# # Moving the scaled messages of the softmax scan from SBUF into a four-deep PSUM rotation

A Trainium2 kernel in raw Bass, reviewed for correctness before it was run.

## The reference

~~~python
import numpy as np
import jax
import jax.numpy as jnp
def _softmax(x, axis=-1):
    return jax.nn.softmax(x, axis=axis)
def _gelu(x):
    return jax.nn.gelu(x, approximate=True)
def _silu(x):
    return jax.nn.silu(x)
def _sigmoid(x):
    return jax.nn.sigmoid(x)
def _layernorm(x, axis=-1, eps=1e-05):
    m = jnp.mean(x, axis=axis, keepdims=True)
    v = jnp.var(x, axis=axis, keepdims=True)
    return (x - m) / jnp.sqrt(v + eps)
def _scatter_add(tgt, idx, src, axis=0):
    return tgt.at[idx].add(src)
def _segment_sum(src, seg, n):
    return jax.ops.segment_sum(src, seg, n)
kernel_name = 'mk_gnn_resnorm_d1_gnn_r32_bbb970'
def setup_inputs(seed: int=0):
    np.random.seed(seed)
    _w = jnp.asarray
    def _rec_inputs():
        import jax
        import jax.numpy as jnp
        _gk = jax.random.key(seed)
        x = -0.000202 + 1 * jax.random.normal(jax.random.fold_in(_gk, 1), (3125, 64), jnp.float32)
        _s = jax.random.randint(jax.random.fold_in(_gk, 2), (50000,), 0, 3125, jnp.int32)
        _d = jax.random.randint(jax.random.fold_in(_gk, 3), (50000,), 0, 3125, jnp.int32)
        _loop = jnp.arange(3125, dtype=jnp.int32)
        src = jnp.concatenate([_s, _d, _loop])
        dst = jnp.concatenate([_d, _s, _loop])
        _o = jnp.argsort(dst, stable=True)
        src = src[_o]
        dst = dst[_o]
        edge_attr_64 = -5.16925e-05 + 1.00005 * jax.random.normal(jax.random.fold_in(_gk, 11), (103125, 64), jnp.float32)
        return (x, src, dst, edge_attr_64)
    x, src, dst, edge_attr_64 = _rec_inputs()
    def _L0_gnn_setup():
        import jax, jax.numpy as jnp
        import numpy as np
        N = 3125
        E = 50000
        C = 64
        H = 64
        L = 4
        EPS_MSG = 1e-07
        LN_EPS = 1e-05
        def _layernorm(x, g, b):
            mu = jnp.mean(x, axis=-1, keepdims=True)
            var = jnp.mean(jnp.square(x - mu), axis=-1, keepdims=True)
            return (x - mu) * jax.lax.rsqrt(var + LN_EPS) * g + b
        def _genconv(h, edge_attr, src, dst, w1, b1, g1, bb1, w2, b2, t):
            msg = jax.nn.relu(h[src] + edge_attr) + EPS_MSG
            m = msg * t
            seg_max = jax.lax.stop_gradient(jax.ops.segment_max(m, dst, num_segments=N))
            ex = jnp.exp(m - seg_max[dst])
            denom = jax.ops.segment_sum(ex, dst, num_segments=N)
            alpha = ex / (denom[dst] + 1e-16)
            agg = jax.ops.segment_sum(msg * alpha, dst, num_segments=N)
            out = h + agg
            z = jax.nn.relu(_layernorm(out @ w1 + b1, g1, bb1))
            return z @ w2 + b2
        key = jax.random.key(seed)
        ks = jax.random.split(key, 16)
        s = 0.05
        return {'x': jax.random.normal(ks[0], (N, C), jnp.float32), 'edge_index': jax.random.randint(ks[1], (2, E), 0, N, jnp.int32), 'edge_attr': jax.random.normal(ks[2], (E, C), jnp.float32), 'enc_node_w': jax.random.normal(ks[3], (C, H), jnp.float32) * s, 'enc_node_b': jnp.zeros((H,), jnp.float32), 'enc_edge_w': jax.random.normal(ks[4], (C, H), jnp.float32) * s, 'enc_edge_b': jnp.zeros((H,), jnp.float32), 'ln_g': jnp.ones((L, H), jnp.float32), 'ln_b': jnp.zeros((L, H), jnp.float32), 'mlp1_w': jax.random.normal(ks[5], (L, H, 2 * H), jnp.float32) * s, 'mlp1_b': jnp.zeros((L, 2 * H), jnp.float32), 'mlp_ln_g': jnp.ones((L, 2 * H), jnp.float32), 'mlp_ln_b': jnp.zeros((L, 2 * H), jnp.float32), 'mlp2_w': jax.random.normal(ks[6], (L, 2 * H, H), jnp.float32) * s, 'mlp2_b': jnp.zeros((L, H), jnp.float32), 't': jnp.ones((L,), jnp.float32)}
    _L0_gnn_all = _L0_gnn_setup()
    _L0_gnn_in = {k: v for k, v in _L0_gnn_all.items() if k in ('enc_node_w', 'enc_node_b', 'enc_edge_w', 'enc_edge_b', 'ln_g', 'ln_b', 'mlp1_w', 'mlp1_b', 'mlp_ln_g', 'mlp_ln_b', 'mlp2_w', 'mlp2_b', 't')}
    del _L0_gnn_all
    return {'x': x, 'src': src, 'dst': dst, 'edge_attr_64': edge_attr_64, 'L0_gnn_enc_node_w': _L0_gnn_in['enc_node_w'], 'L0_gnn_enc_node_b': _L0_gnn_in['enc_node_b'], 'L0_gnn_enc_edge_w': _L0_gnn_in['enc_edge_w'], 'L0_gnn_enc_edge_b': _L0_gnn_in['enc_edge_b'], 'L0_gnn_ln_g': _L0_gnn_in['ln_g'], 'L0_gnn_ln_b': _L0_gnn_in['ln_b'], 'L0_gnn_mlp1_w': _L0_gnn_in['mlp1_w'], 'L0_gnn_mlp1_b': _L0_gnn_in['mlp1_b'], 'L0_gnn_mlp_ln_g': _L0_gnn_in['mlp_ln_g'], 'L0_gnn_mlp_ln_b': _L0_gnn_in['mlp_ln_b'], 'L0_gnn_mlp2_w': _L0_gnn_in['mlp2_w'], 'L0_gnn_mlp2_b': _L0_gnn_in['mlp2_b'], 'L0_gnn_t': _L0_gnn_in['t']}
def reference(x, src, dst, edge_attr_64, L0_gnn_enc_node_w, L0_gnn_enc_node_b, L0_gnn_enc_edge_w, L0_gnn_enc_edge_b, L0_gnn_ln_g, L0_gnn_ln_b, L0_gnn_mlp1_w, L0_gnn_mlp1_b, L0_gnn_mlp_ln_g, L0_gnn_mlp_ln_b, L0_gnn_mlp2_w, L0_gnn_mlp2_b, L0_gnn_t):
    import jax
    import jax.numpy as jnp
    def _L0_gnn_ref(x, edge_index, edge_attr, enc_node_w, enc_node_b, enc_edge_w, enc_edge_b, ln_g, ln_b, mlp1_w, mlp1_b, mlp_ln_g, mlp_ln_b, mlp2_w, mlp2_b, t):
        import jax, jax.numpy as jnp
        import numpy as np
        N = 3125
        E = 50000
        C = 64
        H = 64
        L = 4
        EPS_MSG = 1e-07
        LN_EPS = 1e-05
        def _layernorm(x, g, b):
            mu = jnp.mean(x, axis=-1, keepdims=True)
            var = jnp.mean(jnp.square(x - mu), axis=-1, keepdims=True)
            return (x - mu) * jax.lax.rsqrt(var + LN_EPS) * g + b
        def _genconv(h, edge_attr, src, dst, w1, b1, g1, bb1, w2, b2, t):
            msg = jax.nn.relu(h[src] + edge_attr) + EPS_MSG
            m = msg * t
            seg_max = jax.lax.stop_gradient(jax.ops.segment_max(m, dst, num_segments=N))
            ex = jnp.exp(m - seg_max[dst])
            denom = jax.ops.segment_sum(ex, dst, num_segments=N)
            alpha = ex / (denom[dst] + 1e-16)
            agg = jax.ops.segment_sum(msg * alpha, dst, num_segments=N)
            out = h + agg
            z = jax.nn.relu(_layernorm(out @ w1 + b1, g1, bb1))
            return z @ w2 + b2
        src, dst = (edge_index[0], edge_index[1])
        h = x @ enc_node_w + enc_node_b
        e = edge_attr @ enc_edge_w + enc_edge_b
        h = _genconv(h, e, src, dst, mlp1_w[0], mlp1_b[0], mlp_ln_g[0], mlp_ln_b[0], mlp2_w[0], mlp2_b[0], t[0])
        for i in range(1, L):
            z = jax.nn.relu(_layernorm(h, ln_g[i], ln_b[i]))
            h = h + _genconv(z, e, src, dst, mlp1_w[i], mlp1_b[i], mlp_ln_g[i], mlp_ln_b[i], mlp2_w[i], mlp2_b[i], t[i])
        return jax.nn.relu(_layernorm(h, ln_g[0], ln_b[0]))
    edge_index = jnp.stack([src, dst])
    x = _layernorm(x + _L0_gnn_ref(x, edge_index, edge_attr_64, L0_gnn_enc_node_w, L0_gnn_enc_node_b, L0_gnn_enc_edge_w, L0_gnn_enc_edge_b, L0_gnn_ln_g, L0_gnn_ln_b, L0_gnn_mlp1_w, L0_gnn_mlp1_b, L0_gnn_mlp_ln_g, L0_gnn_mlp_ln_b, L0_gnn_mlp2_w, L0_gnn_mlp2_b, L0_gnn_t), axis=-1)
    return x
_drawn_inputs = setup_inputs
def setup_inputs(seed=0):
    import zlib
    import numpy as np
    out = dict(_drawn_inputs(seed))
    spreads = {'L0_gnn_enc_node_b': (0.0, 0.1),
     'L0_gnn_enc_edge_b': (0.0, 0.1),
     'L0_gnn_ln_g': (1.0, 0.2),
     'L0_gnn_ln_b': (0.0, 0.1),
     'L0_gnn_mlp1_b': (0.0, 0.1),
     'L0_gnn_mlp_ln_g': (1.0, 0.2),
     'L0_gnn_mlp_ln_b': (0.0, 0.1),
     'L0_gnn_mlp2_b': (0.0, 0.1),
     'L0_gnn_t': (1.0, 0.6)}
    factors = {}
    for name, (base, spread) in spreads.items():
        noise = np.random.default_rng([zlib.crc32(name.encode()), seed]).standard_normal(out[name].shape)
        drawn = base * np.exp(spread * noise) if base else spread * noise
        out[name] = jnp.asarray(drawn.astype(out[name].dtype))
    for name, factor in factors.items():
        out[name] = (out[name] * factor).astype(out[name].dtype)
    return out
~~~

## The kernel before

This version passed the check below.

Parts that the change does not touch are left out, as marked.

~~~python
import concourse.bass as bass
from concourse import mybir
from contextlib import ExitStack
P = 128
F = 64
HID = 128
LAYERS = 4
NODES = 3125
EDGES = 103125
NT = -(-NODES // P)
NP_ROWS = NT * P
HALVES = 2
CH = 1024
KT = CH // P
BANK = 512
SLOTS = 3
XS = 3
SQ = 32
NSQ = CH // SQ
FB = F // SQ
NSTORE = P // SQ
EA = -(-EDGES // HALVES)
EB = EDGES - EA
COLS = -(-EA // BANK) * BANK
NCH = -(-COLS // CH)
ROWS = P // HALVES
RC = COLS // ROWS
SKIP = (COLS - EA) // P
BOUNDARY_ROW = NCH * CH * HALVES
ZERO_ROW = BOUNDARY_ROW + 1
TABLE_ROWS = BOUNDARY_ROW + 2
EPS_MSG = 1e-7
LN_EPS = 1e-5
BIG = 1.5e38
FAR = 1 << 20
GROUPS = [(0, 4), (4, 4), (8, 4), (12, 4), (16, 4), (20, 3), (23, 2)]
NG = len(GROUPS)
TG = 4
H0_GROUPS = [(0, 7), (7, 7), (14, 7), (21, 4)]
KEY_SLOTS = 3
KEEP_CHUNKS = 2
KEEP_SLOTS = 2
NKEEP = -(-NCH // KEEP_CHUNKS)
GB = 5
PIECES_1H = NT // GB
SPLIT = 2
PARTS = [(0, SPLIT), (SPLIT, PIECES_1H)]
CHOSEN = [c for c in range(NCH) if c % 2 == 1 and 3 <= c <= 49]
NB1H = len(CHOSEN)
PART_SCALE = [2.0 ** 14, 2.0 ** 13, 2.0 ** 11, 2.0 ** 7, 2.0 ** -1]
BANK_COLS = HALVES * BANK
SUB = NB1H * BANK_COLS // P
# ... lines 53 to 67 left out
GATHERS_BEFORE = [[0] for _ in range(SLOTS)]
# ... lines 69 to 72 left out
def gnn_kernel(nc, x_nodes, x_t, dst_stream, src_tiles, src_banks, attr_t, enc_node_w, enc_node_b, enc_edge_w, enc_edge_b,
# ... lines 74 to 77 left out
    ALU, ACT, AX = mybir.AluOpType, mybir.ActivationFunctionType, mybir.AxisListType
# ... lines 79 to 83 left out
    with ExitStack() as ctx:
        def sb(name, shape, dt=f32):
            return ctx.enter_context(nc.sbuf_tensor(name, shape, dt))
        def slots(name, n, shape, dt=f32):
            return [sb(f"{name}{s}", shape, dt) for s in range(n)]
        def sem(name):
            return ctx.enter_context(nc.semaphore(name))
        def sems(name, n):
            return [sem(f"{name}{s}") for s in range(n)]
        ident = sb("ident", [P, P])
        ones = sb("ones", [P, P])
        eps_col = sb("eps_col", [P, 1])
        enc_edge2 = sb("enc_edge2", [P, P])
# ... lines 97 to 107 left out
        lnb = sb("lnb", [P, LAYERS, F])
        tcol = sb("tcol", [P, LAYERS])
        keep8 = slots("keep", KEEP_SLOTS, [P, KEEP_CHUNKS * CH], u8)
        one_hot = sb("one_hot", [P, PIECES_1H, GB, BANK_COLS], fp8)
        z_parts = sb("z_parts", [P, NT, 3, F], bf16)
        scale_of = sb("scale_of", [P, NT])
        bit_words = sb("bit_words", [P, GB], i32)
        idx = sb("idx", [P, NCH * KT * HALVES], i32)
        attr = slots("attr", SLOTS, [P, CH])
        gath = slots("gath", SLOTS, [P, KT * HALVES * F])
        msg = slots("msg", SLOTS, [P, CH])
        decay = slots("decay", SLOTS, [P, CH])
        peak = slots("peak", SLOTS, [P, CH + 1])
        state_all = sb("state_all", [P, 2, 2, CH])
        state = [state_all[:, s] for s in range(2)]
        rows_all = sb("rows_all", [P, 2, NSQ, 2, SQ])
        rows = [rows_all[:, s] for s in range(2)]
        below = state_all[:, :, :, :].rearrange("p a b c -> p (a b c)")[:, 0:NT * P].rearrange("p (t r) -> p t r", r=P)
        xT = rows_all[:, :, :, :, :].rearrange("p s b q j -> p (s b q j)")[0:F + 1, 0:NP_ROWS]
        ends = sb("ends", [1, 3 * P])
        ends_max = sb("ends_max", [1, F])
        ends_shift = sb("ends_shift", [1, P])
# ... lines 130 to 144 left out
        BW = BANK_COLS // 4
# ... lines 146 to 148 left out
        lane_mask = shared[:, (PIECES_1H + 1 + GB) * BW:(PIECES_1H + 2 + GB) * BW]
        node_in = slots("node_in", 2, [P, TG, F])
        inT = slots("inT", 2, [F + 1, TG * P])
        sq1 = [gath[1][:, s * TG * HID:(s + 1) * TG * HID].rearrange("p (t e) -> p t e", e=HID) for s in range(2)]
        sq2 = slots("sq2", 2, [P, TG, F])
# ... lines 154 to 162 left out
        key_rows = [agg_flat[:, (1 + i) % KEY_SLOTS * RC:((1 + i) % KEY_SLOTS + 1) * RC] for i in range(KEY_SLOTS)]
        dnow = msg[0][:, 0:RC].bitcast(i32)
        dbef = msg[1][:, 0:RC].bitcast(i32)
        keepc = msg[2][:, 0:RC // 4].bitcast(u8)
        scratch = state_all[:, :, :, :].rearrange("p a b c -> p (a b c)")
        src_i, lane_i32, blk_i = (scratch[:, n * SUB:(n + 1) * SUB].bitcast(i32) for n in (0, 1, 2))
# ... lines 169 to 180 left out
        query = sb("query", [P, NT])
        diag = sb("diag", [P, P])
        nbelow = sb("nbelow", [P, NT, HALVES])
        row_f = sb("row_f", [P, NT])
        row_i = sb("row_i", [P, NT], i32)
        cnt_le = sb("cnt_le", [P, NT])
        cnt_eq = sb("cnt_eq", [P, NT])
        in_b = sb("in_b", [P, NT])
        pos_f = sb("pos_f", [P, NT])
        to_end = sb("to_end", [P, NT])
        pos_i = sb("pos_i", [P, NT], i32)
        X = [ctx.enter_context(nc.psum_tensor(f"X{s}", [P, CH], f32)) for s in range(XS)]
        pt = [ctx.enter_context(nc.psum_tensor(f"pt{s}", [P, BANK], f32)) for s in range(2)]
        in_bank = [X[0][:, s * BANK:(s + 1) * BANK] for s in range(2)]
        hid_bank = [X[1][:, s * BANK:(s + 1) * BANK] for s in range(2)]
        turn_bank = [X[2][:, s * BANK:(s + 1) * BANK] for s in range(2)]
        conv_bank = [pt[0], pt[1]]
        h0_bank = [in_bank[0], in_bank[1], hid_bank[0], hid_bank[1]]
        settled = sem("settled")
        x_landed, dst_landed, consts_landed, consts_set = sem("x_landed"), sem("dst_landed"), sem("consts_landed"), sem("consts_set")
        params_landed, t_landed, idx_landed, nodes_landed = sem("params_landed"), sem("t_landed"), sem("idx_landed"), sem("nodes_landed")
        pool_set, ident_set, zero_stored = sem("pool_set"), sem("ident_set"), sem("zero_stored")
        keep_ready, keep_stored, keep_landed = sem("keep_ready"), sem("keep_stored"), sems("keep_landed", KEEP_SLOTS)
        banks_landed, bits_steps, bits_ready, bits_stored = sem("banks_landed"), sem("bits_steps"), sem("bits_ready"), sem("bits_stored")
        bits_landed, build_steps, built = sem("bits_landed"), sem("build_steps"), sem("built")
        used, hot_stored, hot_landed = sem("used"), sems("hot_stored", len(PARTS)), sems("hot_landed", len(PARTS))
        split_steps, z_split, attr_used = sem("split_steps"), sem("z_split"), sem("attr_used")
        keys_stored, prep = sem("keys_stored"), sem("prep")
        diag_ready, bounds_ready, h0_ready, h0_copied = sem("diag_ready"), sem("bounds_ready"), sem("h0_ready"), sem("h0_copied")
        rows_found, keys_gathered = sem("rows_found"), sems("keys_gathered", KEY_SLOTS)
        keys_counted, counted_le, pos_ready = sem("keys_counted"), sem("counted_le"), sem("pos_ready")
        centred, weights_ready = sem("centred"), sem("weights_ready")
        z_ready, z_stored = sem("z_ready"), sem("z_stored")
        attr_landed, gathered, stored = sems("attr_landed", SLOTS), sems("gathered", SLOTS), sems("stored", 2)
        x_ready, msg_ready, tm_ready, pen_ready = sem("x_ready"), sem("msg_ready"), sem("tm_ready"), sem("pen_ready")
        run_max, last_max, shifted = sem("run_max"), sem("last_max"), sem("shifted")
        above_ready, exp_ready, below_ready, decay_ready = sem("above_ready"), sem("exp_ready"), sem("below_ready"), sem("decay_ready")
        weighted, den_ready, num_ready = sem("weighted"), sem("den_ready"), sem("num_ready")
        den_turned, rows_ready = sem("den_turned"), sem("rows_ready")
        ends_t, ends_shifted, ends_exped, ends_step = sem("ends_t"), sem("ends_shifted"), sem("ends_exped"), sem("ends_step")
        ends_ready, ends_stored = sem("ends_ready"), sem("ends_stored")
        agg_gathered = sems("agg_gathered", NG)
        nb_ready = sem("nb_ready")
        node_step, in_ready, in_t, in_copied = sem("node_step"), sem("in_ready"), sem("in_t"), sem("in_copied")
        hidden_ready, hidden_sq, var1_ready, sd1_ready = sem("hidden_ready"), sem("hidden_sq"), sem("var1_ready"), sem("sd1_ready")
# ... lines 226 to 228 left out
        fin_ready, out_stored = sem("fin_ready"), sem("out_stored")
        block = ctx.enter_context(nc.Block())
        N_X, N_DST, N_CONST, N_PARAM = 3, 6, 3, 7
        PREP_CHUNKS = range(1, 1 + NT)
        @block.sync
        def _(sp):
# ... lines 235 to 237 left out
            for h in range(HALVES):
                sp.dma_start(dnow[h * ROWS:(h + 1) * ROWS, :], dst_now[h]).then_inc(dst_landed, 16)
                sp.dma_start(dbef[h * ROWS:(h + 1) * ROWS, :], dst_before[h]).then_inc(dst_landed, 16)
                sp.dma_start(last_i[:, h:h + 1], dst_stream[h:h + 1, COLS:COLS + 1].broadcast_to([P, 1])).then_inc(dst_landed, 16)
            sp.dma_start(idx[:, :], src_tiles).then_inc(idx_landed, 16)
            sp.wait_ge(consts_set, 1)
# ... lines 244 to 252 left out
            def load_keep(k):
# ... lines 254 to 259 left out
                for h in range(HALVES):
                    sp.dma_start(keep8[k % KEEP_SLOTS][h * F:(h + 1) * F, 0:n],
                                 keep_stream[h][:, at:at + n].broadcast_to([F, n])).then_inc(keep_landed[k % KEEP_SLOTS], 16)
            def load_bits(n):
                if n == 0:
# ... lines 265 to 268 left out
                sp.dma_start(shared[:, 0:(PIECES_1H + 1) * BW].bitcast(u8).rearrange("p (r c) -> p r c", c=BANK_COLS),
                             bits_dram[:, n * BANK_COLS:(n + 1) * BANK_COLS].unsqueeze(0)
                             .broadcast_to([P, PIECES_1H + 1, BANK_COLS])).then_inc(bits_landed, 16)
            def store_part(n, part):
                a, b = PARTS[part]
# ... lines 274 to 291 left out
            load_keep(0)
            sp.dma_start(tcol[:, :], t_in.broadcast_to([P, LAYERS])).then_inc(t_landed, 16)
            sp.wait_ge(keep_ready, 2)
            sp.dma_start(keys_dram, keys).then_inc(keys_stored, 16)
# ... lines 296 to 305 left out
            sp.dma_start(w2[:, :, :], mlp2_w).then_inc(params_landed, 16)
            sp.dma_start(b2[:, :, :], mlp2_b.broadcast_to([P, LAYERS, F])).then_inc(params_landed, 16)
            sp.dma_start(g1c[:, :], mlp_ln_g).then_inc(params_landed, 16)
            sp.dma_start(b1c[:, :], mlp_ln_b).then_inc(params_landed, 16)
            sp.dma_start(lng[:, :, :], ln_g.broadcast_to([P, LAYERS, F])).then_inc(params_landed, 16)
            sp.dma_start(lnb[:, :, :], ln_b.broadcast_to([P, LAYERS, F])).then_inc(params_landed, 16)
            sp.dma_start(x_sb[:, :, :], x_nodes).then_inc(nodes_landed, 16)
            sp.dma_start(rows_table[ZERO_ROW:ZERO_ROW + 1, :], zero_row[:, :]).then_inc(zero_stored, 16)
# ... lines 314 to 361 left out
        def _(pool):
# ... lines 363 to 382 left out
            for layer in range(LAYERS):
# ... lines 384 to 408 left out
                for i, (t0, n) in enumerate(GROUPS):
                    for t in range(t0, t0 + n):
                        pool.indirect_dma_start(out=agg[:, t, :], out_offset=None, in_=rows_table,
                                                in_offset=bass.IndirectOffsetOnAxis(ap=pos_i[:, t:t + 1], axis=0))\
                            .then_inc(agg_gathered[i], 16)
        @block.tensor
        def _(pe):
            pe.wait_ge(x_landed, 16 * N_X)
            pe.wait_ge(consts_set, 3)
            for i, (t0, n) in enumerate(H0_GROUPS):
                for t in range(t0, t0 + n):
                    last = nc.tensor.matmul(h0_bank[i][:, (t - t0) * F:(t - t0 + 1) * F], xT[:, t * P:(t + 1) * P],
                                            enc_node[:, :], start=True, stop=True)
                last.then_inc(h0_ready, 1)
            pe.wait_ge(diag_ready, 1)
            nc.tensor.matmul(pt[0][:, 0:P], ones[:, :], diag[:, :], start=True, stop=True).then_inc(bounds_ready, 1)
            pe.wait_ge(consts_landed, 16 * N_CONST)
            pe.wait_ge(pool_set, 2)
            pe.wait_ge(h0_copied, len(H0_GROUPS))
            def edge_product(layer, c):
                g = layer * NCH + c
                s = g % SLOTS
                pe.wait_ge(attr_landed[s], 16 * (g // SLOTS + 1))
                if g >= XS:
                    pe.wait_ge(msg_ready, g - XS + 1)
                for b in range(0, width(c), BANK):
                    last = nc.tensor.matmul(X[g % XS][:, b:b + BANK], enc_edge2[:, :], attr[s][:, b:b + BANK],
                                            start=True, stop=False)
                last.then_inc(attr_used, 1)
            def add_by_one_hot(layer, c, part):
                x = X[(layer * NCH + c) % XS]
                n = one_hot_bank(c)
                if part == 0 and n == 0:
                    pe.wait_ge(z_split, layer + 1)
                if layer > 0:
                    pe.wait_ge(hot_landed[part], 16 * ((layer - 1) * NB1H + n + 1))
                for i in range(*PARTS[part]):
                    if layer == 0:
                        pe.wait_ge(built, n * PIECES_1H + i + 1)
                    for k in range(GB):
                        for third in range(3):
                            for h in range(HALVES):
                                last = nc.tensor.matmul(x[h * F:(h + 1) * F, BANK:CH], z_parts[:, i * GB + k, third, :],
                                                        one_hot[:, i, k, h * BANK:(h + 1) * BANK], start=False,
                                                        stop=(i * GB + k == NT - 1 and third == 2))
                    last.then_inc(used, 1)
            def add_rows(layer, c):
                g = layer * NCH + c
                s = g % SLOTS
                pe.wait_ge(gathered[s], 16 * (layer * GATHERS_BEFORE[s][-1] + GATHERS_BEFORE[s][c // SLOTS + 1]))
                for k in range(gathered_tiles(c)):
                    last = nc.tensor.matmul(X[g % XS][:, k * P:(k + 1) * P], gath[s][:, k * P:(k + 1) * P], ident[:, :],
                                            is_transpose=True, start=False, stop=((k + 1) * P % BANK == 0))
                last.then_inc(x_ready, 1)
            def turn_in(q, i, n):
                pe.wait_ge(in_ready, q + 1)
                for k in range(n):
                    last = nc.tensor.transpose(in_bank[q % 2][0:F, k * P:(k + 1) * P], node_in[q % 2][:, k, :], ident[:, :])
                last.then_inc(in_t, 1)
            def hidden(q, i, n, layer):
                pe.wait_ge(in_copied, q + 1)
                for k in range(n):
                    last = nc.tensor.matmul(hid_bank[q % 2][:, k * HID:(k + 1) * HID], inT[q % 2][:, k * P:(k + 1) * P],
                                            w1[:, layer, :], start=True, stop=True)
                last.then_inc(hidden_ready, 1)
            def turn_hid(q, i, n):
                pe.wait_ge(hid_ready, q + 1)
                for k in range(n):
                    last = nc.tensor.transpose(turn_bank[q % 2][:, k * P:(k + 1) * P], hid[q % 2][:, k, :], ident[:, :])
                last.then_inc(hid_t, 1)
            def convolve(q, i, n, layer):
                pe.wait_ge(hid_copied, q + 1)
                for k in range(n):
                    last = nc.tensor.matmul(conv_bank[q % 2][:, k * F:(k + 1) * F], hidT[q % 2][:, k * P:(k + 1) * P],
                                            w2[:, layer, :], start=True, stop=True)
                last.then_inc(conv_ready, 1)
            for layer in range(LAYERS):
                if layer > 0:
                    pe.wait_ge(h_added, layer * NG)
                edge_product(layer, 0)
                edge_product(layer, 1)
                for c in range(NCH):
                    add_rows(layer, c)
                    if one_hot_bank(c + 1) is not None:
                        add_by_one_hot(layer, c + 1, 1)
                    if c + 2 < NCH:
                        edge_product(layer, c + 2)
                    if one_hot_bank(c + 2) is not None:
                        add_by_one_hot(layer, c + 2, 0)
                g = layer * NCH + NCH - 1
                w = width(NCH - 1)
                last_col = [peak[(g + 1) % SLOTS][:, 0:1], state[g % 2][:, 0, w - 1:w], state[g % 2][:, 1, w - 1:w]]
                pe.wait_ge(num_ready, g + 1)
                for n, col in enumerate(last_col):
                    last = nc.tensor.matmul(in_bank[1][0:1, n * P:(n + 1) * P], col, ident[:, :], start=True, stop=True)
                last.then_inc(ends_t, 1)
                if layer == 0:
                    pe.wait_ge(weights_ready, 1)
                for i in range(NG + 1):
                    q = layer * NG + i
                    if i < NG:
# ... lines 510 to 517 left out
        def _(act):
            def penalties(layer, c):
                g = layer * NCH + c
                s = g % SLOTS
                w = width(c)
                k, at = layer * NKEEP + c // KEEP_CHUNKS, c % KEEP_CHUNKS * CH
                act.wait_ge(keep_landed[k % KEEP_SLOTS], 16 * HALVES * (k // KEEP_SLOTS + 1))
                if g >= SLOTS:
                    act.wait_ge(num_ready, g - SLOTS + 1)
                nc.scalar.activation(decay[s][:, 0:w], keep8[k % KEEP_SLOTS][:, at:at + w], ACT.Copy,
                                     scale=BIG, bias=-BIG).then_inc(pen_ready, 1)
            def messages(layer, c):
                g = layer * NCH + c
                s = g % SLOTS
                w = width(c)
                act.wait_ge(x_ready, g + 1)
                if g >= SLOTS:
                    act.wait_ge(num_ready, g - SLOTS + 1)
                nc.scalar.activation(msg[s][:, 0:w], X[g % XS][:, 0:w], ACT.Relu, bias=edge_bias[:, :]).then_inc(msg_ready, 1)
                act.wait_ge(msg_ready, g + 1)
                nc.scalar.activation(peak[s][:, 1:w + 1], msg[s][:, 0:w], ACT.Copy, scale=tcol[:, layer:layer + 1])\
                    .then_inc(tm_ready, 1)
            def exponents(layer, c):
                g = layer * NCH + c
                s = g % SLOTS
                w = width(c)
                a, d = peak[s][:, 0:w], decay[s][:, 0:w]
                act.wait_ge(last_max, g + 1)
                act.wait_ge(shifted, g + 1)
                nc.scalar.activation(a, d, ACT.Relu, scale=-1.0).then_inc(below_ready, 1)
                act.wait_ge(below_ready, g + 1)
                nc.scalar.activation(d, d, ACT.Relu).then_inc(above_ready, 1)
                nc.scalar.activation(a, a, ACT.Exp, scale=-1.0).then_inc(exp_ready, 1)
                act.wait_ge(above_ready, g + 1)
                nc.scalar.activation(d, d, ACT.Exp, scale=-1.0).then_inc(decay_ready, 1)
            def denominators(layer, i):
                t, n = GROUPS[i]
                act.wait_ge(agg_gathered[i], 16 * n * (layer + 1))
                nc.scalar.activation(nb[(layer * NG + i) % 2][:, 0:n, :].rearrange("p t (f j) -> p t f j", f=FB),
                                     agg_parts[:, t:t + n, :, 0, :], ACT.Copy, bias=1e-16)\
                    .then_inc(nb_ready, 1)
            def copy_in(q, n):
                act.wait_ge(in_t, q + 1)
                nc.scalar.activation(inT[q % 2][0:F, 0:n * P], in_bank[q % 2][0:F, 0:n * P], ACT.Copy).then_inc(in_copied, 1)
            def square_hidden(q, n):
                act.wait_ge(hidden_ready, q + 1)
                nc.scalar.activation(sq1[q % 2][:, 0:n, :], hid_bank[q % 2][:, 0:n * HID].rearrange("p (k e) -> p k e", k=n),
                                     ACT.Square).then_inc(hidden_sq, 1)
            def deviation(count, ready, var, sd, n, scale, done):
                act.wait_ge(ready, count)
                nc.scalar.activation(sd[:, 0:n], var[:, 0:n], ACT.Sqrt, bias=eps_col[:, :], scale=scale).then_inc(done, 1)
            def copy_hid(q, n, layer):
                act.wait_ge(hid_t, q + 1)
                nc.scalar.activation(hidT[q % 2][:, 0:n * P], turn_bank[q % 2][:, 0:n * P], ACT.Relu,
                                     bias=b1c[:, layer:layer + 1], scale=g1c[:, layer:layer + 1]).then_inc(hid_copied, 1)
            def square_h(q, t, n):
                act.wait_ge(h_added, q + 1)
                nc.scalar.activation(sq2[q % 2][:, 0:n, :], h_sb[:, t:t + n, :], ACT.Square).then_inc(h_sq, 1)
            def write_z(q, t, n):
                act.wait_ge(zn_ready, q + 1)
                nc.scalar.activation(z_sb[:, t:t + n, :], zn[q % 2][:, 0:n, :], ACT.Relu).then_inc(z_ready, 1)
            def square_y(i, n):
                act.wait_ge(y_ready, i + 1)
                nc.scalar.activation(sq3[i % 2][:, 0:n, :], yn[i % 2][:, 0:n, :], ACT.Square).then_inc(y_sq, 1)
            for i, (t, n) in enumerate(H0_GROUPS):
                act.wait_ge(h0_ready, i + 1)
                nc.scalar.activation(z_sb[:, t:t + n, :], h0_bank[i][:, 0:n * F].rearrange("p (t f) -> p t f", f=F), ACT.Copy)\
                    .then_inc(h0_copied, 1)
            act.wait_ge(consts_landed, 16 * N_CONST)
            act.wait_ge(consts_set, 5)
            for layer in range(LAYERS):
                for c in range(NCH):
                    if c == 0:
                        penalties(layer, 0)
                        if layer == 0:
                            act.wait_ge(t_landed, 16)
                    messages(layer, c)
                    exponents(layer, c)
                    if c < NCH - 1:
                        penalties(layer, c + 1)
                act.wait_ge(ends_shifted, layer + 1)
                nc.scalar.activation(ends_exp[:, :], ends_shift[:, :], ACT.Exp).then_inc(ends_exped, 1)
                if layer == 0:
                    act.wait_ge(params_landed, 16 * N_PARAM)
                denominators(layer, 0)
                for i in range(NG + 3):
# ... lines 604 to 625 left out
        def _(dve):
            v = nc.vector
            class Steps:
                def __init__(self, s, n=0):
                    self.s, self.n = s, n
                def mark(self, ins):
                    self.n += 1
                    ins.then_inc(self.s, 1)
                def wait(self):
                    dve.wait_ge(self.s, self.n)
                def link(self, ins):
                    self.mark(ins)
                    self.wait()
            v.memset(enc_edge2[:, :], 0.0).then_inc(consts_set, 1)
            v.memset(ones[:, :], 1.0).then_inc(consts_set, 1)
            v.memset(xT[F:F + 1, :], 1.0).then_inc(consts_set, 1)
            v.memset(zero_row[:, :], 0.0).then_inc(consts_set, 1)
            v.memset(eps_col[:, :], LN_EPS).then_inc(consts_set, 1)
            p = Steps(prep)
            for k in range(GB):
                p.mark(v.memset(bit_words[:, k:k + 1], 0x01010101 << (2 + k)))
                p.mark(v.memset(scale_of[:, :].rearrange("p (i k) -> p i k", k=GB)[:, :, k:k + 1], PART_SCALE[k]))
            p.mark(v.memset(peak[0][:, 0:1], 0.0))
            p.mark(v.memset(sign[0:ROWS, :], 1.0))
            p.mark(v.memset(inT[0][F:F + 1, :], 1.0))
            p.mark(v.memset(inT[1][F:F + 1, :], 1.0))
            p.link(v.memset(sign[ROWS:P, :], -1.0))
            dve.wait_ge(dst_landed, 16 * N_DST)
            v.tensor_tensor(keepc[:, :], dnow[:, :], dbef[:, :], ALU.is_equal).then_inc(keep_ready, 1)
            v.tensor_scalar(keys, dnow[:, :], sign[:, :], None, ALU.mult).then_inc(keep_ready, 1)
            dve.wait_ge(ident_set, 2)
            dve.wait_ge(keep_ready, 2)
            v.tensor_scalar(diag[:, :], ident[:, :], keys[:, 0:1], None, ALU.mult).then_inc(diag_ready, 1)
            dve.wait_ge(pool_set, 1)
            p.mark(v.tensor_copy(node_f[:, :], node_i[:, :]))
            p.link(v.tensor_copy(last_f[:, :], last_i[:, :]))
            p.link(v.tensor_tensor(pen_same[:, :], last_f[:, 0:1], last_f[:, 1:2], ALU.is_equal))
            p.mark(v.tensor_scalar(pen_same[:, :], pen_same[:, :], BIG, -BIG, ALU.mult, ALU.add))
            p.mark(v.tensor_scalar(at_end[:, :], node_f[:, :], last_f[:, 0:1], None, ALU.is_equal))
            p.link(v.tensor_scalar(in_a[:, :], node_f[:, :], last_f[:, 0:1], None, ALU.is_le))
            p.link(v.tensor_scalar(query[:, :], in_a[:, :], 2.0, -1.0, ALU.mult, ALU.add))
            p.link(v.tensor_tensor(query[:, :], query[:, :], node_f[:, :], ALU.mult))
            dve.wait_ge(bounds_ready, 1)
            p.link(v.tensor_tensor(below, pt[0][:, 0:P].unsqueeze(1).broadcast_to([P, NT, P]),
                                   query[:, :].unsqueeze(2).broadcast_to([P, NT, P]), ALU.is_le))
            p.link(v.tensor_reduce(out=nbelow[:, :, :], in_=below.rearrange("p t (h r) -> p t h r", h=HALVES),
                                   op=ALU.add, axis=AX.X))
            p.link(v.tensor_tensor(row_f[:, :], nbelow[:, :, 0], nbelow[:, :, 1], ALU.subtract))
            p.link(v.tensor_scalar(row_f[:, :], row_f[:, :], float(-ROWS), None, ALU.add))
            p.link(v.tensor_tensor(row_f[:, :], row_f[:, :], in_a[:, :], ALU.mult))
            p.link(v.tensor_tensor(row_f[:, :], row_f[:, :], nbelow[:, :, 1], ALU.add))
            p.link(v.tensor_scalar(row_f[:, :], row_f[:, :], float(ROWS - 1), None, ALU.add))
            v.tensor_copy(row_i[:, :], row_f[:, :]).then_inc(rows_found, 1)
            def turn_state(layer, c, q, done):
                g = layer * NCH + c
                w = width(c)
                v.transpose(rows[g % 2][:, 0:w // SQ, q, :], state[g % 2][:, q, 0:w].rearrange("p (b j) -> p b j", j=SQ))\
                    .then_inc(done, 1)
            def running_max(layer, c):
                g = layer * NCH + c
                s = g % SLOTS
                w = width(c)
                dve.wait_ge(tm_ready, g + 1)
                dve.wait_ge(pen_ready, g + 1)
                if g > 0:
                    dve.wait_ge(last_max, g)
                v.tensor_tensor_scan(out=peak[s][:, 0:w], data0=peak[s][:, 0:w], data1=decay[s][:, 0:w], initial=-BIG,
                                     op0=ALU.max, op1=ALU.add).then_inc(run_max, 1)
                dve.wait_ge(run_max, g + 1)
                if g >= 2:
                    dve.wait_ge(num_ready, g - 1)
                v.tensor_tensor(peak[(g + 1) % SLOTS][:, 0:1], peak[s][:, w - 1:w], peak[s][:, w:w + 1], ALU.max)\
                    .then_inc(last_max, 1)
                v.scalar_tensor_tensor(out=decay[s][:, 0:w], in0=msg[s][:, 0:w], scalar=tcol[:, layer:layer + 1],
                                       in1=peak[s][:, 0:w], op0=ALU.mult, op1=ALU.subtract).then_inc(shifted, 1)
            def denominator_sums(layer, c):
                g = layer * NCH + c
                s = g % SLOTS
                w, before = width(c), width((c - 1) % NCH)
                dve.wait_ge(exp_ready, g + 1)
                dve.wait_ge(decay_ready, g + 1)
                if g >= 2:
                    dve.wait_ge(rows_ready, g - 1)
                v.tensor_tensor_scan(out=state[g % 2][:, 0, 0:w], data0=decay[s][:, 0:w], data1=peak[s][:, 0:w],
                                     initial=state[(g - 1) % 2][:, 0, before - 1:before], op0=ALU.mult, op1=ALU.add).then_inc(den_ready, 1)
                dve.wait_ge(den_ready, g + 1)
                v.tensor_tensor(peak[s][:, 0:w], peak[s][:, 0:w], msg[s][:, 0:w], ALU.mult).then_inc(weighted, 1)
            def numerator_sums(layer, c):
                g = layer * NCH + c
                s = g % SLOTS
                w, before = width(c), width((c - 1) % NCH)
                if g >= 2:
                    dve.wait_ge(stored[g % 2], 16 * NSTORE * (g // 2))
                turn_state(layer, c, 0, den_turned)
                dve.wait_ge(weighted, g + 1)
                if g >= 1:
                    dve.wait_ge(num_ready, g)
                v.tensor_tensor_scan(out=state[g % 2][:, 1, 0:w], data0=decay[s][:, 0:w], data1=peak[s][:, 0:w],
                                     initial=state[(g - 1) % 2][:, 1, before - 1:before], op0=ALU.mult, op1=ALU.add).then_inc(num_ready, 1)
                dve.wait_ge(num_ready, g + 1)
                dve.wait_ge(den_turned, g + 1)
                turn_state(layer, c, 1, rows_ready)
            def softmax_sums(layer, c):
                if c == NCH - 1:
                    numerator_sums(layer, c - 1)
                running_max(layer, c)
                if 0 < c < NCH - 1:
# ... lines 733 to 736 left out
            def split_z(layer):
# ... lines 738 to 742 left out
                d = Steps(split_steps, layer * 4)
                d.link(v.tensor_tensor(z_rest, z_sb[:, :, :], scale_of[:, :].unsqueeze(2).broadcast_to([P, NT, F]), ALU.mult))
                d.link(v.tensor_copy(z_parts[:, :, 0, :], z_rest))
                d.link(v.tensor_tensor(z_rest, z_rest, z_parts[:, :, 0, :], ALU.subtract))
                d.link(v.tensor_copy(z_parts[:, :, 1, :], z_rest))
                v.tensor_tensor(z_parts[:, :, 2, :], z_rest, z_parts[:, :, 1, :], ALU.subtract).then_inc(z_split, 1)
            def find_bits():
                dve.wait_ge(banks_landed, 16)
                d = Steps(bits_steps)
                d.mark(v.tensor_single_scalar(lane_i32, src_i, P - 1, ALU.bitwise_and))
                d.link(v.tensor_single_scalar(blk_i, src_i, P.bit_length() - 1, ALU.arith_shift_right))
                d.mark(v.tensor_copy(bits[:, PIECES_1H, :], lane_i32))
                d.link(v.tensor_copy(blk, blk_i))
                d.link(v.tensor_scalar(five, blk, float(GB), None, ALU.is_ge))
# ... lines 757 to 832 left out
            def merge_ends(layer):
# ... lines 834 to 838 left out
                e.mark(v.tensor_tensor(ends_shift[:, 0:F], ends[:, 0:F], ends_max[:, :], ALU.subtract))
                v.tensor_tensor(ends_shift[:, F:P], ends[:, F:P], ends_max[:, :], ALU.subtract).then_inc(ends_shifted, 1)
                dve.wait_ge(ends_exped, layer + 1)
                e.mark(v.tensor_tensor(ends_w[:, 0, :], ends[:, P:2 * P], ends_exp[:, :], ALU.mult))
# ... lines 843 to 858 left out
            def nodes(layer):
                final = layer == LAYERS - 1
                numerators(layer, 0)
                for i in range(NG + 4 if final else NG + 2):
# ... lines 863 to 881 left out
                    if 2 <= i <= NG + 1:
                        (t2, n2), s2 = GROUPS[i - 2], (q - 2) % 2
                        dve.wait_ge(conv_ready, q - 1)
                        v.tensor_tensor(h_sb[:, t2:t2 + n2, :], h_sb[:, t2:t2 + n2, :],
                                        conv_bank[s2][:, 0:n2 * F].rearrange("p (t f) -> p t f", f=F), ALU.add).then_inc(h_added, 1)
                    if i + 1 < NG:
                        numerators(layer, i + 1)
# ... lines 889 to 945 left out
def kernel(x, src, dst, edge_attr_64, L0_gnn_enc_node_w, L0_gnn_enc_node_b, L0_gnn_enc_edge_w, L0_gnn_enc_edge_b,
# ... lines 947 to 996 left out
    args = [nc.dram_tensor(k, a.shape, mybir.dt.from_np(a.dtype), kind="ExternalInput").ap() for k, a in arrays.items()]
    f32 = mybir.dt.float32
    args.append(nc.dram_tensor("z_table", (NP_ROWS, F), f32).ap())
    args.append(nc.dram_tensor("rows_table", (TABLE_ROWS, 2 * F), f32).ap())
    args.append(nc.dram_tensor("keep_dram", (HALVES, COLS), mybir.dt.uint8).ap())
    args.append(nc.dram_tensor("keys_dram", (P, RC), f32).ap())
    args.append(nc.dram_tensor("bits_dram", (PIECES_1H + 1, NB1H * BANK_COLS), mybir.dt.uint8).ap())
    args.append(nc.dram_tensor("one_hot_dram", (NB1H * P, PIECES_1H, GB, BANK_COLS), mybir.dt.float8e5).ap())
    args.append(nc.dram_tensor("y_out", (NODES, F), f32, kind="ExternalOutput").ap())
# ... lines 1006 to 1009 left out
~~~

## The change

The SBUF buffers `peak` go away. The scaled message is written back over its own PSUM tile, and the shift, exponent and weighting steps work there in place. The running maximum is built in the penalty buffer `decay`, and two small `top` columns carry it between chunks. `pt` is folded into a fourth `X` tile, so PSUM becomes a four-deep rotation, and the relu and exponent steps are reordered so that ScalarE waits less between dependent operations.

~~~diff
--- before.py
+++ after.py
@@ -13,9 +13,9 @@
 CH = 1024
 KT = CH // P
 BANK = 512
 SLOTS = 3
-XS = 3
+XS = 4
 SQ = 32
 NSQ = CH // SQ
 FB = F // SQ
 NSTORE = P // SQ
@@ -116,9 +116,9 @@
         attr = slots("attr", SLOTS, [P, CH])
         gath = slots("gath", SLOTS, [P, KT * HALVES * F])
         msg = slots("msg", SLOTS, [P, CH])
         decay = slots("decay", SLOTS, [P, CH])
-        peak = slots("peak", SLOTS, [P, CH + 1])
+        top = slots("top", 2, [P, 1])
         state_all = sb("state_all", [P, 2, 2, CH])
         state = [state_all[:, s] for s in range(2)]
         rows_all = sb("rows_all", [P, 2, NSQ, 2, SQ])
         rows = [rows_all[:, s] for s in range(2)]
@@ -189,13 +189,12 @@
         pos_f = sb("pos_f", [P, NT])
         to_end = sb("to_end", [P, NT])
         pos_i = sb("pos_i", [P, NT], i32)
         X = [ctx.enter_context(nc.psum_tensor(f"X{s}", [P, CH], f32)) for s in range(XS)]
-        pt = [ctx.enter_context(nc.psum_tensor(f"pt{s}", [P, BANK], f32)) for s in range(2)]
         in_bank = [X[0][:, s * BANK:(s + 1) * BANK] for s in range(2)]
         hid_bank = [X[1][:, s * BANK:(s + 1) * BANK] for s in range(2)]
         turn_bank = [X[2][:, s * BANK:(s + 1) * BANK] for s in range(2)]
-        conv_bank = [pt[0], pt[1]]
+        conv_bank = [X[3][:, s * BANK:(s + 1) * BANK] for s in range(2)]
         h0_bank = [in_bank[0], in_bank[1], hid_bank[0], hid_bank[1]]
         settled = sem("settled")
         x_landed, dst_landed, consts_landed, consts_set = sem("x_landed"), sem("dst_landed"), sem("consts_landed"), sem("consts_set")
         params_landed, t_landed, idx_landed, nodes_landed = sem("params_landed"), sem("t_landed"), sem("idx_landed"), sem("nodes_landed")
@@ -212,9 +211,9 @@
         centred, weights_ready = sem("centred"), sem("weights_ready")
         z_ready, z_stored = sem("z_ready"), sem("z_stored")
         attr_landed, gathered, stored = sems("attr_landed", SLOTS), sems("gathered", SLOTS), sems("stored", 2)
         x_ready, msg_ready, tm_ready, pen_ready = sem("x_ready"), sem("msg_ready"), sem("tm_ready"), sem("pen_ready")
-        run_max, last_max, shifted = sem("run_max"), sem("last_max"), sem("shifted")
+        first_max, run_max, last_max, shifted = sem("first_max"), sem("run_max"), sem("last_max"), sem("shifted")
         above_ready, exp_ready, below_ready, decay_ready = sem("above_ready"), sem("exp_ready"), sem("below_ready"), sem("decay_ready")
         weighted, den_ready, num_ready = sem("weighted"), sem("den_ready"), sem("num_ready")
         den_turned, rows_ready = sem("den_turned"), sem("rows_ready")
         ends_t, ends_shifted, ends_exped, ends_step = sem("ends_t"), sem("ends_shifted"), sem("ends_exped"), sem("ends_step")
@@ -420,18 +419,18 @@
                     last = nc.tensor.matmul(h0_bank[i][:, (t - t0) * F:(t - t0 + 1) * F], xT[:, t * P:(t + 1) * P],
                                             enc_node[:, :], start=True, stop=True)
                 last.then_inc(h0_ready, 1)
             pe.wait_ge(diag_ready, 1)
-            nc.tensor.matmul(pt[0][:, 0:P], ones[:, :], diag[:, :], start=True, stop=True).then_inc(bounds_ready, 1)
+            nc.tensor.matmul(conv_bank[0][:, 0:P], ones[:, :], diag[:, :], start=True, stop=True).then_inc(bounds_ready, 1)
             pe.wait_ge(consts_landed, 16 * N_CONST)
             pe.wait_ge(pool_set, 2)
             pe.wait_ge(h0_copied, len(H0_GROUPS))
             def edge_product(layer, c):
                 g = layer * NCH + c
                 s = g % SLOTS
                 pe.wait_ge(attr_landed[s], 16 * (g // SLOTS + 1))
                 if g >= XS:
-                    pe.wait_ge(msg_ready, g - XS + 1)
+                    pe.wait_ge(num_ready, g - XS + 1)
                 for b in range(0, width(c), BANK):
                     last = nc.tensor.matmul(X[g % XS][:, b:b + BANK], enc_edge2[:, :], attr[s][:, b:b + BANK],
                                             start=True, stop=False)
                 last.then_inc(attr_used, 1)
@@ -496,9 +495,9 @@
                     if one_hot_bank(c + 2) is not None:
                         add_by_one_hot(layer, c + 2, 0)
                 g = layer * NCH + NCH - 1
                 w = width(NCH - 1)
-                last_col = [peak[(g + 1) % SLOTS][:, 0:1], state[g % 2][:, 0, w - 1:w], state[g % 2][:, 1, w - 1:w]]
+                last_col = [top[g % 2][:, :], state[g % 2][:, 0, w - 1:w], state[g % 2][:, 1, w - 1:w]]
                 pe.wait_ge(num_ready, g + 1)
                 for n, col in enumerate(last_col):
                     last = nc.tensor.matmul(in_bank[1][0:1, n * P:(n + 1) * P], col, ident[:, :], start=True, stop=True)
                 last.then_inc(ends_t, 1)
@@ -531,26 +530,25 @@
                 s = g % SLOTS
                 w = width(c)
                 act.wait_ge(x_ready, g + 1)
                 if g >= SLOTS:
-                    act.wait_ge(num_ready, g - SLOTS + 1)
+                    act.wait_ge(weighted, g - SLOTS + 1)
                 nc.scalar.activation(msg[s][:, 0:w], X[g % XS][:, 0:w], ACT.Relu, bias=edge_bias[:, :]).then_inc(msg_ready, 1)
                 act.wait_ge(msg_ready, g + 1)
-                nc.scalar.activation(peak[s][:, 1:w + 1], msg[s][:, 0:w], ACT.Copy, scale=tcol[:, layer:layer + 1])\
+                nc.scalar.activation(X[g % XS][:, 0:w], msg[s][:, 0:w], ACT.Copy, scale=tcol[:, layer:layer + 1])\
                     .then_inc(tm_ready, 1)
             def exponents(layer, c):
                 g = layer * NCH + c
                 s = g % SLOTS
                 w = width(c)
-                a, d = peak[s][:, 0:w], decay[s][:, 0:w]
-                act.wait_ge(last_max, g + 1)
+                x, r = X[g % XS][:, 0:w], decay[s][:, 0:w]
                 act.wait_ge(shifted, g + 1)
-                nc.scalar.activation(a, d, ACT.Relu, scale=-1.0).then_inc(below_ready, 1)
+                nc.scalar.activation(r, x, ACT.Relu).then_inc(above_ready, 1)
+                nc.scalar.activation(x, x, ACT.Relu, scale=-1.0).then_inc(below_ready, 1)
+                act.wait_ge(above_ready, g + 1)
+                nc.scalar.activation(r, r, ACT.Exp, scale=-1.0).then_inc(decay_ready, 1)
                 act.wait_ge(below_ready, g + 1)
-                nc.scalar.activation(d, d, ACT.Relu).then_inc(above_ready, 1)
-                nc.scalar.activation(a, a, ACT.Exp, scale=-1.0).then_inc(exp_ready, 1)
-                act.wait_ge(above_ready, g + 1)
-                nc.scalar.activation(d, d, ACT.Exp, scale=-1.0).then_inc(decay_ready, 1)
+                nc.scalar.activation(x, x, ACT.Exp, scale=-1.0).then_inc(exp_ready, 1)
             def denominators(layer, i):
                 t, n = GROUPS[i]
                 act.wait_ge(agg_gathered[i], 16 * n * (layer + 1))
                 nc.scalar.activation(nb[(layer * NG + i) % 2][:, 0:n, :].rearrange("p t (f j) -> p t f j", f=FB),
@@ -644,9 +642,9 @@
             p = Steps(prep)
             for k in range(GB):
                 p.mark(v.memset(bit_words[:, k:k + 1], 0x01010101 << (2 + k)))
                 p.mark(v.memset(scale_of[:, :].rearrange("p (i k) -> p i k", k=GB)[:, :, k:k + 1], PART_SCALE[k]))
-            p.mark(v.memset(peak[0][:, 0:1], 0.0))
+            p.mark(v.memset(top[1][:, :], 0.0))
             p.mark(v.memset(sign[0:ROWS, :], 1.0))
             p.mark(v.memset(inT[0][F:F + 1, :], 1.0))
             p.mark(v.memset(inT[1][F:F + 1, :], 1.0))
             p.link(v.memset(sign[ROWS:P, :], -1.0))
@@ -665,9 +663,9 @@
             p.link(v.tensor_scalar(in_a[:, :], node_f[:, :], last_f[:, 0:1], None, ALU.is_le))
             p.link(v.tensor_scalar(query[:, :], in_a[:, :], 2.0, -1.0, ALU.mult, ALU.add))
             p.link(v.tensor_tensor(query[:, :], query[:, :], node_f[:, :], ALU.mult))
             dve.wait_ge(bounds_ready, 1)
-            p.link(v.tensor_tensor(below, pt[0][:, 0:P].unsqueeze(1).broadcast_to([P, NT, P]),
+            p.link(v.tensor_tensor(below, conv_bank[0][:, 0:P].unsqueeze(1).broadcast_to([P, NT, P]),
                                    query[:, :].unsqueeze(2).broadcast_to([P, NT, P]), ALU.is_le))
             p.link(v.tensor_reduce(out=nbelow[:, :, :], in_=below.rearrange("p t (h r) -> p t h r", h=HALVES),
                                    op=ALU.add, axis=AX.X))
             p.link(v.tensor_tensor(row_f[:, :], nbelow[:, :, 0], nbelow[:, :, 1], ALU.subtract))
@@ -686,31 +684,30 @@
                 s = g % SLOTS
                 w = width(c)
                 dve.wait_ge(tm_ready, g + 1)
                 dve.wait_ge(pen_ready, g + 1)
+                x, m = X[g % XS][:, 0:w], decay[s][:, 0:w]
                 if g > 0:
                     dve.wait_ge(last_max, g)
-                v.tensor_tensor_scan(out=peak[s][:, 0:w], data0=peak[s][:, 0:w], data1=decay[s][:, 0:w], initial=-BIG,
+                v.tensor_tensor(m[:, 0:1], m[:, 0:1], top[(g - 1) % 2][:, :], ALU.add).then_inc(first_max, 1)
+                dve.wait_ge(first_max, g + 1)
+                v.tensor_tensor_scan(out=m[:, 1:w], data0=x[:, 0:w - 1], data1=m[:, 1:w], initial=m[:, 0:1],
                                      op0=ALU.max, op1=ALU.add).then_inc(run_max, 1)
                 dve.wait_ge(run_max, g + 1)
-                if g >= 2:
-                    dve.wait_ge(num_ready, g - 1)
-                v.tensor_tensor(peak[(g + 1) % SLOTS][:, 0:1], peak[s][:, w - 1:w], peak[s][:, w:w + 1], ALU.max)\
-                    .then_inc(last_max, 1)
-                v.scalar_tensor_tensor(out=decay[s][:, 0:w], in0=msg[s][:, 0:w], scalar=tcol[:, layer:layer + 1],
-                                       in1=peak[s][:, 0:w], op0=ALU.mult, op1=ALU.subtract).then_inc(shifted, 1)
+                v.tensor_tensor(top[g % 2][:, :], m[:, w - 1:w], x[:, w - 1:w], ALU.max).then_inc(last_max, 1)
+                v.tensor_tensor(x, x, m, ALU.subtract).then_inc(shifted, 1)
             def denominator_sums(layer, c):
                 g = layer * NCH + c
                 s = g % SLOTS
                 w, before = width(c), width((c - 1) % NCH)
                 dve.wait_ge(exp_ready, g + 1)
                 dve.wait_ge(decay_ready, g + 1)
                 if g >= 2:
                     dve.wait_ge(rows_ready, g - 1)
-                v.tensor_tensor_scan(out=state[g % 2][:, 0, 0:w], data0=decay[s][:, 0:w], data1=peak[s][:, 0:w],
+                v.tensor_tensor_scan(out=state[g % 2][:, 0, 0:w], data0=decay[s][:, 0:w], data1=X[g % XS][:, 0:w],
                                      initial=state[(g - 1) % 2][:, 0, before - 1:before], op0=ALU.mult, op1=ALU.add).then_inc(den_ready, 1)
                 dve.wait_ge(den_ready, g + 1)
-                v.tensor_tensor(peak[s][:, 0:w], peak[s][:, 0:w], msg[s][:, 0:w], ALU.mult).then_inc(weighted, 1)
+                v.tensor_tensor(X[g % XS][:, 0:w], X[g % XS][:, 0:w], msg[s][:, 0:w], ALU.mult).then_inc(weighted, 1)
             def numerator_sums(layer, c):
                 g = layer * NCH + c
                 s = g % SLOTS
                 w, before = width(c), width((c - 1) % NCH)
@@ -719,9 +716,9 @@
                 turn_state(layer, c, 0, den_turned)
                 dve.wait_ge(weighted, g + 1)
                 if g >= 1:
                     dve.wait_ge(num_ready, g)
-                v.tensor_tensor_scan(out=state[g % 2][:, 1, 0:w], data0=decay[s][:, 0:w], data1=peak[s][:, 0:w],
+                v.tensor_tensor_scan(out=state[g % 2][:, 1, 0:w], data0=decay[s][:, 0:w], data1=X[g % XS][:, 0:w],
                                      initial=state[(g - 1) % 2][:, 1, before - 1:before], op0=ALU.mult, op1=ALU.add).then_inc(num_ready, 1)
                 dve.wait_ge(num_ready, g + 1)
                 dve.wait_ge(den_turned, g + 1)
                 turn_state(layer, c, 1, rows_ready)
~~~

## The check

The check is the build for the chip, then a run in the instruction-level simulator with its race detector on. The run must end, and the outputs must be finite and agree with the reference within bounds. The ways it can end:

A. it passes
B. a data race: two accesses to the same memory (SBUF, PSUM or DRAM) that nothing orders, a PSUM bank conflict among them
C. a semaphore race: a wait that different increments can meet, or an increment or clear that is not ordered with a wait and can change what the wait sees
D. deadlock or hang: instructions wait on each other for ever, whether the build finds the cycle, the simulator stops, or the run times out
E. NaN or inf turns up in an output or on the way
F. wrong values: finite, but they differ from the reference by more than the check allows
G. a read of memory that was never written or still holds another tile's data, or an access out of bounds
H. the build refuses the kernel: no space, an operand or instruction that the hardware rules do not allow, or a check of the builder such as low-precision accumulation
I. the chip stops the program with an error

## The review, before the run

**PSUM space.** Four `X` tiles of 4 KiB per partition fill exactly eight banks. `pt` is gone and `conv_bank` now lies in `X[3]`. Safe, provided that no left-out line still names `pt` or `peak`.

**PE reuse of X.** `edge_product` waits `num_ready, g - XS + 1`, so the numerator scan of chunk g-4 has finished. That scan is the last reader of its tile. PE issues `edge_product(c+2)` after `add_rows(c)`, and num(c-2) needs only `x_ready` up to chunk c-1. There is no cycle.

**Layer turns.** With NCH = 51, layer 1 starts in X[3] and X[0]. `pe.wait_ge(h_added, layer * NG)` covers every DVE read of `conv_bank`, and all other node-phase reads precede it. The `ends` matmuls into X[0] wait for the layer's last `num_ready`. Safe.

**msg and decay.** `msg[s]` is now released by `weighted`, whose multiply is its last reader. `decay[s]` is still released by `num_ready`. Safe.

**top.** At g = 0 the code reads `top[1]`, which is memset and linked. Later reads wait `last_max, g`. PE reads `top[g % 2]` after `num_ready`, and the `ends` exchange precedes its reuse. Safe.

**Values.** m[0] = pen[0] + top, then m[i] = max(m[i-1], x[i-1]) + pen[i]. This is the old exclusive maximum. A boundary gives x - m near 1.5e38, which is finite, so decay is 0 and the weight is 1.

**Operand rules.** The Trainium skill's PSUM page allows one PSUM tensor input per VectorE instruction. Each new scan, subtract and multiply pairs one PSUM input with one SBUF input, and all writes are fp32. ScalarE and VectorE writes leave the written-bits alone, and `start=True` resets them. Safe.

**Removed ACT wait on `last_max`.** `shifted` follows it on DVE. The passing code already relies on such in-order completion: `ends_shift[:, 0:F]` is covered only by the later `ends_shifted`. Probably safe.

**Early use of X[3].** The bounds matmul now lands in `conv_bank[0]`, which is X[3], and DVE reads it for `below`. `edge_product(0, 3)` writes X[3] with g = 3 < XS, so it takes no semaphore wait on the reader. Order must come indirectly. The load into `src_i` reuses the storage of `below`, so its issuer must wait for DVE. That issuer is probably SP before it loads attr chunk 3, which PE waits for. This is plausible but lies in left-out lines.

**Least trusted place: in-place overwrites on one engine with no wait between.** In `exponents`, `nc.scalar.activation(r, x, ACT.Relu)` reads all of x. The next instruction, `nc.scalar.activation(x, x, ACT.Relu, scale=-1.0)`, overwrites x. `act.wait_ge(above_ready, g + 1)` comes only after both.

In `running_max`, the `top` update reads `x[:, w - 1:w]`. `v.tensor_tensor(x, x, m, ALU.subtract)` then writes that column without waiting on `last_max`.

The earlier version kept a wait at each visible hazard of this shape:
- `below_ready` stood before `d` was overwritten.
- `den_ready` still stands before the multiply that overwrites the scan's input.
- `rows_ready` still stands before `state` is rewritten, although DVE is both reader and writer.

The engines run in order, and the skill's VectorE page measures staleness only for read-after-write, so the numbers should be right. The question is whether the race detector accepts program order alone for write-after-read. The code's own discipline suggests it may not. Two such pairs occur in each of 204 chunks, so if the rule applies, the first chunk trips it.

Chances: A 41, B 47, C 1, D 2, E 1, F 3, G 1, H 3, I 1.

Forecast: B

## The result

The version failed with a data race.

~~~text
RaceCondition: Single-core race (core 0)
WRITE(X0) without proper synchronization with prior op READ(X0) which is DVE instruction #71, but this WRITE is only synchronized with DVE instructions through #70.
Prior Instruction I-31747 : DVE TensorTensor wait:S[run_max]>=1 out=[dt.float32@top0_set:[[1, 128], [1, 1]]] in=[dt.float32@decay0_set+1023:[[1024, 128], [1, 1]], dt.float32@X0_set+1023:[[1024, 128], [1, 1]]] op=AluOpType.max  update:S[last_max]++1
Current Instruction I-31748 : DVE TensorTensor out=[dt.float32@X0_set:[[1024, 128], [1, 1024]]] in=[dt.float32@X0_set:[[1024, 128], [1, 1024]], dt.float32@decay0_set:[[1024, 128], [1, 1024]]] op=AluOpType.subtract  update:S[shifted]++1
~~~

## The repair

A later version passed the same check. Against the failing version:

~~~diff
--- before.py
+++ after.py
@@ -535,18 +535,19 @@
                 nc.scalar.activation(msg[s][:, 0:w], X[g % XS][:, 0:w], ACT.Relu, bias=edge_bias[:, :]).then_inc(msg_ready, 1)
                 act.wait_ge(msg_ready, g + 1)
                 nc.scalar.activation(X[g % XS][:, 0:w], msg[s][:, 0:w], ACT.Copy, scale=tcol[:, layer:layer + 1])\
                     .then_inc(tm_ready, 1)
             def exponents(layer, c):
                 g = layer * NCH + c
                 s = g % SLOTS
                 w = width(c)
                 x, r = X[g % XS][:, 0:w], decay[s][:, 0:w]
+                act.wait_ge(last_max, g + 1)
                 act.wait_ge(shifted, g + 1)
                 nc.scalar.activation(r, x, ACT.Relu).then_inc(above_ready, 1)
                 nc.scalar.activation(x, x, ACT.Relu, scale=-1.0).then_inc(below_ready, 1)
                 act.wait_ge(above_ready, g + 1)
                 nc.scalar.activation(r, r, ACT.Exp, scale=-1.0).then_inc(decay_ready, 1)
                 act.wait_ge(below_ready, g + 1)
                 nc.scalar.activation(x, x, ACT.Exp, scale=-1.0).then_inc(exp_ready, 1)
             def denominators(layer, i):
                 t, n = GROUPS[i]
@@ -687,19 +688,20 @@
                 dve.wait_ge(pen_ready, g + 1)
                 x, m = X[g % XS][:, 0:w], decay[s][:, 0:w]
                 if g > 0:
                     dve.wait_ge(last_max, g)
                 v.tensor_tensor(m[:, 0:1], m[:, 0:1], top[(g - 1) % 2][:, :], ALU.add).then_inc(first_max, 1)
                 dve.wait_ge(first_max, g + 1)
                 v.tensor_tensor_scan(out=m[:, 1:w], data0=x[:, 0:w - 1], data1=m[:, 1:w], initial=m[:, 0:1],
                                      op0=ALU.max, op1=ALU.add).then_inc(run_max, 1)
                 dve.wait_ge(run_max, g + 1)
-                v.tensor_tensor(top[g % 2][:, :], m[:, w - 1:w], x[:, w - 1:w], ALU.max).then_inc(last_max, 1)
+                v.scalar_tensor_tensor(out=top[g % 2][:, :], in0=msg[s][:, w - 1:w], scalar=tcol[:, layer:layer + 1],
+                                       in1=m[:, w - 1:w], op0=ALU.mult, op1=ALU.max).then_inc(last_max, 1)
                 v.tensor_tensor(x, x, m, ALU.subtract).then_inc(shifted, 1)
             def denominator_sums(layer, c):
                 g = layer * NCH + c
                 s = g % SLOTS
                 w, before = width(c), width((c - 1) % NCH)
                 dve.wait_ge(exp_ready, g + 1)
                 dve.wait_ge(decay_ready, g + 1)
                 if g >= 2:
                     dve.wait_ge(rows_ready, g - 1)
~~~

## Which parts matter

Each of these was run through the same check:

- only the part of the repair at lines 544 to 544 (from `act.wait_ge(shifted, g + 1)`) of the failing version: failed with a data race, as before
- only the part of the repair at lines 696 to 696 (from `v.tensor_tensor(top[g % 2][:, :], m[:, w - 1:w], x[:, w - 1:w], ALU.ma`) of the failing version: passed the check

## Why

**The fault.** The pair lies in `running_max`, on the Vector engine:

- `v.tensor_tensor(top[g % 2][:, :], m[:, w - 1:w], x[:, w - 1:w], ALU.max)` reads the last column of `x`.
- `v.tensor_tensor(x, x, m, ALU.subtract)` follows directly and overwrites all of `x`, that column included.

No wait stands between them. The first increments `last_max`, and nothing waits for that value before the second.

**How the message arises.** The prior instruction carries `wait:S[run_max]>=1`. The code waits `run_max, g + 1`, so g = 0: layer 0, chunk 0, the first trip. Here `x` is `X0_set`, `m` is `decay0_set`, `w` is 1024, and the column read sits at offset 1023.

The wait on `run_max` shows the Vector engine that the scan has finished. That fits the report's "only synchronized with DVE instructions through #70". The `top` update is #71. The subtract writes X0 at offsets 0 to 1023 while the read at offset 1023 is not known to be finished. This is a write after a read on one engine, ordered by issue order alone.

The version before the change had no such pair here. Its `last_max` instruction read `peak[s]`, and the next instruction wrote `decay[s]`. Doing the shift in place made the next write land on what `last_max` had just read.

**What cures it.** The run with only the repair at line 696 passed, so that line decides. The `top` update becomes a `scalar_tensor_tensor` that takes `msg[s][:, w - 1:w]` times `tcol` and then the maximum with `m`. `x` had been written as `msg` scaled by the same `tcol` column, so the value is the same maximum. The instruction no longer touches X, so the subtract has no unfinished reader of X left to overtake. The scan, which also reads `x`, is covered by `dve.wait_ge(run_max, g + 1)`. The conflict itself is gone, so the repair does more than silence the report.

The new read of `msg[s]` is safe by the lines shown: there ScalarE rewrites `msg[s]` only after `weighted`, which the Vector engine signals later in the same chunk.

**What has nothing to do with it.** `act.wait_ge(last_max, g + 1)` in `exponents` holds ScalarE only. It cannot order these two Vector instructions, since the Vector engine waits for nothing between them, and the run with that part alone failed with a data race as before. The line 696 run passed without it, so the check accepts `shifted` as covering the earlier `last_max` instruction, including that instruction's read of `m` before ScalarE overwrites `decay[s]`.

A `dve.wait_ge(last_max, g + 1)` before the subtract should also order the pair, at the price of one more wait per chunk. Not run.

**What stays open.** `exponents` holds a similar pair: `nc.scalar.activation(r, x, ACT.Relu)` reads `x`, and the next activation overwrites it with no wait between. The line 696 run kept that pair and passed. One visible difference is that both ScalarE instructions walk the same columns in the same order, while the Vector pair reads one column and then writes 1024. Another is the engine. The evidence does not show which of these, if either, the detector goes by.

## On a chip

Nothing shown measures this pair on a chip. The Trainium skill's page on VectorE reports stale data for a same-engine read-after-write with no semaphore, but no case of a write after a read. Going by the code, the one-column read is issued first and column 1023 is the last that the subtract writes, so wrong values look unlikely; that is an inference, not run.

## The review in hindsight

The forecast was right, and the deciding step was to look at in-place overwrites after an unwaited read. It named the exact pair: the `top` update reads `x[:, w - 1:w]`, and the subtract "then writes that column without waiting on `last_max`". The argument that the code elsewhere keeps a wait at such places pointed the right way.

One flaw is real. The review put the `exponents` pair first and treated both as the same hazard: "Two such pairs occur in each of 204 chunks, so if the rule applies, the first chunk trips it." The line 696 run leaves the ScalarE pair as it was and passes. What the check reports is therefore narrower than every write after an unwaited read on one engine, and only one of the two pairs was a fault to the check. The review did not compare what the two pairs access: a full-width read before a full-width write in one, a single column before a full-width write in the other.

Its "Probably safe" on the removed ScalarE wait for `last_max` is borne out by the same run.

## What to carry to other kernels

When a change makes an operation in-place, list every earlier reader of that buffer on the same engine and find the wait that covers each one. A wait on the reader before last does not cover the last one: here `run_max` covered the scan and left the one-column read open. A wait on another engine does not by itself order two instructions of this one. Taking the same value from another buffer can remove the hazard without an extra wait; check then that the next write to that buffer is ordered after the new read.
